# A change to a kernel

A Trainium2 kernel in raw Bass. Each change is traced through the code before it is run; then its result is given, and at the end why.

## The inputs

From the reference program:

~~~python
kernel_name = 'mk_conv_preact_d2_conv_nchw256_r4_79ef8e'
~~~

The reference program's inputs, by name, type and shape:

~~~text
x: float32 [8, 64, 16, 16]
L0_conv_Wq: float32 [64, 64]
L0_conv_Wk: float32 [64, 64]
L0_conv_Wv: float32 [64, 64]
L0_conv_off_w: float32 [144, 64, 3, 3]
L0_conv_off_b: float32 [144]
L0_conv_attn_w: float32 [72, 64, 3, 3]
L0_conv_attn_b: float32 [72]
L0_conv_Wo: float32 [64, 64]
L1_conv_p1_w: float32 [32, 64, 3, 3]
L1_conv_p1_b: float32 [32]
L1_conv_p2_w: float32 [32, 64, 3, 3]
L1_conv_p2_b: float32 [32]
L1_conv_p_w: float32 [64, 32, 3, 3]
L1_conv_p_gn_g: float32 [64]
L1_conv_p_gn_b: float32 [64]
L1_conv_c1_w: float32 [64, 64, 1, 1]
L1_conv_gn1_g: float32 [64]
L1_conv_gn1_b: float32 [64]
L1_conv_c2_w: float32 [64, 64, 3, 3]
L1_conv_c2_b: float32 [64]
~~~

## The kernel

This version passes the check below. Parts that the changes do not touch are left out, as marked.

~~~python
from contextlib import ExitStack
import numpy as np
import concourse.bass as bass
from concourse import mybir
ALU = mybir.AluOpType
ACT = mybir.ActivationFunctionType
F32 = mybir.dt.float32
F32R = mybir.dt.float32r
I32 = mybir.dt.int32
AX_X = mybir.AxisListType.X
N, C, H, W = 8, 64, 16, 16
HEADS, KS = 8, 3
K2 = KS * KS
HD = C // HEADS
CD = 32
P = 128
HALF = N // 2
DUO = 2
HW = H * W
PW = W + 2
NCH = 3 * K2 * HEADS
KHW = K2 * HEADS * W
EPS = 1e-5
LO_ROW = 32
STEP = 0.5 * (W - 1) * (2.0 / W)
CHUNKS = ((0, 2), (2, 4), (6, 4), (10, 4), (14, 2))
NC = len(CHUNKS)
XM = 4
CKM = K2 * XM * HEADS
CXM = XM * HEADS
CVM = XM * C
CONV_BANKS = ((1,), (0, 1), (0, 1), (0, 1), (0,))
WIN = 2
ND = 2 * WIN + 1
# ... lines 35 to 47 stand in the diff
WARM_LOAD, WARM_START, WARM_CHUNK = 14, 18, (0, 0, 0, 16, 10)
WARM_IN = (5, 4, 0)
PARTS = 3
G0, G_IN, G_C1, G_P, NORMS = 0, 1, 3, 5, 7
C_GT = 0
# ... lines 53 to 55 left out
C_ID = C_RAMP + 2 * W - 1
NCONST = C_ID + P
def shape_constants():
# ... lines 59 to 61 left out
    same_group = (i[:, None] % C) // 2 == (i[None, :] % C) // 2
    c[:, C_GB:C_GB + P] = 0.5 * (same_group & (i[:, None] // C == i[None, :] // C))
    c[:, C_GD:C_GD + P] = c[:, C_GB:C_GB + P] * np.where(i[:, None] == i[None, :], 1, -1)
    for half in range(2):
        c[:, C_GT + half * P:C_GT + (half + 1) * P] = 0.5 * (same_group & (i[:, None] // C == half))
    c[:, C_RAMP:C_RAMP + 2 * W - 1] = np.arange(1 - W, W)
    return c
def build(nc, x, consts, w_off, w_v, off_bias, w_o, w12, b12, wp, wc1, wc2, vecs, out):
    with ExitStack() as ctx:
        def sb(name, shape, dt=F32):
            return ctx.enter_context(nc.sbuf_tensor(name, shape, dt))
        def sem(name):
# ... lines 74 to 80 stand in the diff
        wp_s = sb("wp_s", [P, K2, 2, C])
        w_v_s = sb("w_v_s", [P, C])
        bias_s = sb("bias_s", [P, NCH])
        bias_r = sb("bias_r", [P, NCH], F32R)
# ... lines 85 to 97 stand in the diff
        edge = sb("edge", [P, CKM])
        vmin = sb("vmin", [P, NC])
        vfar_sum = sb("vfar_sum", [P, NC])
        vflag = sb("vflag", [P, 2, NC])
        vtotal = sb("vtotal", [1, 1])
        vcount = sb("vcount", [1, 1], I32)
# ... lines 104 to 109 stand in the diff
        hat_flat = hat[:, :, :, :].rearrange("p b d s -> p (b d s)")
        fdist = hat_flat[:, 0:2 * KHW].rearrange("p (a k q) -> p a k q", a=2, k=K2)
        fprod = hat_flat[:, 2 * KHW:3 * KHW].rearrange("p (k q) -> p k q", k=K2)
        fpart = hat_flat[:, 3 * KHW:3 * KHW + W * C].rearrange("p (x c) -> p x c", c=C)
        far_sum = prod[:, 0:W * C].rearrange("p (x c) -> p x c", c=C)
        far_t = prod[:, W * C:2 * W * C].rearrange("p (j q) -> p j q", q=P)
        vec_s = sb("vec_s", [P, 5])
        b12_s = sb("b12_s", [P, 1])
        bn = sb("bn", [P, NORMS, HALF, 6])
        mv = sb("mv", [P, NORMS, HALF, 2])
        sq = sb("sq", [P, NORMS, N])
        ab = sb("ab", [P, NORMS, 4, N])
        half_pow = sb("half_pow", [P, N])
        x1 = sb("x1", [P, HALF, HW])
        neg_b = sb("neg_b", [P, 1])
        w_raw = prod[:, 0:K2 * NCH].rearrange("p (t q) -> p t q", q=NCH)
        with ExitStack() as conv_scope:
            def conv_sb(name, shape, dt=F32R):
                return conv_scope.enter_context(nc.sbuf_tensor(name, shape, dt))
            g_t = conv_sb("g_t", [C, PW, PW, N], F32)
            g_pair = conv_sb("g_pair", [P, PW, PW, N])
            g_cross = conv_sb("g_cross", [P, PW, PW, N])
            w_pair = conv_sb("w_pair", [P, 2 * KS, NCH])
            w_v_pair = conv_sb("w_v_pair", [P, C])
            w_v_cross = conv_sb("w_v_cross", [P, C])
# ... lines 135 to 142 stand in the diff
        g2 = sb("g2", [P, HALF, PW, PW])
        u_flat = u[:, :, :, :].rearrange("p k x h -> p (k x h)")
        res, x1_b = (u_flat[:, i * HALF * HW:(i + 1) * HALF * HW].rearrange("p (n q) -> p n q", q=HW)
                     for i in range(2))
        psum = ctx.enter_context(nc.psum_tensor("bank", [P, 8, 512], F32))
        bank = [psum[:, i, :] for i in range(8)]
        comb_bank, cell_bank, y0_banks = bank[4], bank[5], bank[6:8]
# ... lines 150 to 157 left out
        v_zero = sem("v_zero")
        w_high = sem("w_high")
        w_pair_ready = sem("w_pair_ready")
        w_split = sem("w_split")
# ... lines 162 to 164 left out
        step = sem("step")
        stats_in = sem("stats_in")
        stats_ps = sem("stats_ps")
        var_ready = sem("var_ready")
        rstd_ready = sem("rstd_ready")
        norm_ready = sem("norm_ready")
        g_zero = sem("g_zero")
        g_ready = sem("g_ready")
# ... lines 173 to 185 stand in the diff
        cell_ps = sem("cell_ps")
        part_ready = sem("part_ready")
        part_used = sem("part_used")
        flag_in = sem("flag_in")
        flag_ps = sem("flag_ps")
# ... lines 191 to 213 left out
        far_v0 = sem("far_v0")
# ... lines 215 to 222 left out
        v_dram = nc.dram_tensor("v_rows", [P + 2 * (H - 1) * N, W * C], F32, kind="Internal").ap()
# ... lines 224 to 226 left out
        lo, hi = slice(0, C), slice(C, P)
        def inner(tile, n0, n, part=slice(0, P)):
            return tile[part, n0:n0 + n, 1:H + 1, 1:W + 1]
        def rows_cols(ap):
            return ap.rearrange("p (y x) -> p y x", x=W)
        def pair_stats(s):
            b, q = {G_IN: (5, 0), G_IN + 1: (4, 0), G_C1: (2, HW), G_C1 + 1: (6, HW), G_P: (0, HW),
                    G_P + 1: (4, HW)}[s]
            return bank[b][:, q:q + 3 * DUO]
        def cell_blocks(c, g):
# ... lines 237 to 248 stand in the diff
        @block.sync
        def _(sp):
            sp.dma_start(x_b[lo, :, :], x_d[0:HALF].rearrange("n c p -> c n p")).then_inc(ld_x[0], 16)
            sp.dma_start(cst[:, 0:C_GB], consts[:, 0:C_GB]).then_inc(ld_gt, 16)
            sp.dma_start(w_raw[lo], w_off).then_inc(ld_w0[1], 16)
            sp.wait_ge(bias_zero, 1)
            for row in (0, LO_ROW):
                sp.dma_start(bias_s[row:row + 1, :], off_bias).then_inc(ld_w0[2], 16)
            for rows in (lo, hi):
                sp.dma_start(w_v_s[rows, :], w_v).then_inc(ld_w0[0], 16)
            sp.dma_start(w_o_s[:, :], w_o).then_inc(ld_w0[3], 16)
# ... lines 260 to 270 stand in the diff
                sp.dma_start(wc1_s[rows, :], wc1).then_inc(ld_c, 16)
                sp.dma_start(wc2_s[rows, :, :], wc2).then_inc(ld_c, 16)
            sp.wait_ge(wp_zero, 1)
            for half in range(2):
                for k in range(2):
                    rows = slice(half * C + k * CD, half * C + (k + 1) * CD)
                    sp.dma_start(wp_s[rows, :, k, :], wp).then_inc(ld_wp, 16)
            sp.wait_ge(flag_sb, 1)
            count = sp.value_load(vcount[0:1, 0:1], min_val=0, max_val=2 * NC * P)
            with sp.If(count > 0):
                sp.wait_ge(far_row_done, 1)
                pad = (H - 1) * N
                flat = vfar[:, 0:W, :].rearrange("p x c -> p (x c)")
# ... lines 284 to 290 stand in the diff
                    sp.dma_start(vfar[:, PADX:PADX + W, :].rearrange("p x c -> p (x c)"),
                                 v_dram[bass.ds(k * N, P), :]).then_inc(far_v, 16)
            for n in range(0, HALF, 2):
                sp.wait_ge(res_ready, n + 1)
                for half, rows in enumerate((lo, hi)):
                    sp.dma_start(out_d[n, half], res[rows, n, :]).then_inc(stored, 16)
            sp.wait_ge(stored, 2 * 16 * HALF)
        @block.gpsimd
        def _(pool):
# ... lines 300 to 306 left out
            nc.gpsimd.memset(v[:, :, :, :], 0.0).then_inc(v_zero, 1)
            pool.wait_ge(zeroed, 2)
            nc.gpsimd.tensor_tensor(pow_out[:, :], ones[:, :], half_pow[:, 0:1], ALU.pow).then_inc(pow_warm, 1)
            def rstd(s, cols):
                pool.wait_ge(var_ready, s + 1)
                nc.gpsimd.tensor_tensor(ab[:, s, 2, 0:cols], ab[:, s, 1, 0:cols], half_pow[:, 0:cols],
                                        ALU.pow).then_inc(rstd_ready, 1)
            rstd(G0, N)
            pool.wait_ge(rstd_ready, 1)
            pool.wait_ge(w_high, 3)
# ... lines 317 to 324 stand in the diff
            nc.gpsimd.memset(keep[:, :].rearrange("p (r i) -> p r i", i=W)[:, :, W - 1:W], 0.0)
            for padded in (g1, pooled, g2):
                last = nc.gpsimd.memset(padded[:, :, :, :], 0.0)
            last.then_inc(borders, 1)
            for s in range(G_IN, NORMS):
                rstd(s, DUO)
        DVE_IMAGES = 6
        def image_parts(n):
            rows = (lo, hi)[n // HALF]
            return (g_t[:, 1:W + 1, 1:H + 1, n].rearrange("p x y -> p y x"), rows_cols(x_b[rows, n % HALF, :]),
                    ab[rows, G0, 2, n:n + 1], ab[rows, G0, 3, n:n + 1])
        @block.scalar
        def _(act):
            act.dma_start(x_b[hi, :, :], x_d[HALF:N].rearrange("n c p -> c n p")).then_inc(ld_x[1], 16)
            act.dma_start(w_raw[hi], w_off).then_inc(ld_w0[1], 16)
            act.wait_ge(zeroed, 1)
            nc.scalar.activation(warm[:, :], ones[:, :], ACT.Sigmoid)
            act.wait_ge(ld_w0[1], 32)
            act.wait_ge(zeroed, 2)
            nc.scalar.activation(w_pair[hi, 0::2, :], w_raw[hi, 1::KS, :], ACT.Copy).then_inc(w_high, 1)
            nc.scalar.activation(w_cross[:, :, :], w_raw, ACT.Copy).then_inc(w_high, 1)
            act.wait_ge(g_zero, 1)
            act.wait_ge(norm_ready, 1)
            for n in range(DVE_IMAGES, N):
                to, image, scale, shift = image_parts(n)
                nc.scalar.activation(to, image, ACT.Identity, bias=shift, scale=scale).then_inc(g_ready, 1)
            def copy_high(r):
                act.wait_ge(g_high, r + 1)
                xa, xb = RANGES[r]
                xl = max(xa, 1)
                nc.scalar.activation(g_pair[hi, xl - 1:xb - 1], g_pair[lo, xl:xb], ACT.Copy)
                nc.scalar.activation(g_cross[hi, xa:xb], g_pair[lo, xa:xb], ACT.Copy).then_inc(g_copied, 1)
            act.wait_ge(ld_w0[2], 32)
            nc.scalar.activation(bias_r[:, :], bias_s[:, :], ACT.Copy).then_inc(w_high, 1)
            copy_high(0)
            copy_high(1)
            def copy_values():
# ... lines 362 to 371 stand in the diff
                if c == 0:
                    for j in range(2):
                        last = nc.scalar.activation(u[:, :, x0 + j, :],
                                                    bank[1 + j][:, j * NCH:(j + 1) * NCH].rearrange(
                                                        "p (k h) -> p k h", h=HEADS), ACT.Copy)
                for b, k in enumerate(CONV_BANKS[c] if c else ()):
                    xa = x0 + 2 * b
                    last = nc.scalar.activation(u[:, :, xa:xa + 2, :].rearrange("p k x h -> p x k h"),
# ... lines 380 to 406 stand in the diff
                if c:
                    act.wait_ge(cell_ps, len(GROUPS) * (c - 1) + g + 1)
                nc.scalar.activation(cell_t[0:size, b0:b0 + n, :],
                                     bank_ps[0:size, 0:n * P].rearrange("p (b q) -> p b q", q=P),
                                     ACT.Copy).then_inc(cell_ts, 1)
            def evacuate(c):
                x0, w = CHUNKS[c]
                act.wait_ge(part_used, ND * (c + 1))
                nc.scalar.activation(comb_t[:, x0 // 2:(x0 + w) // 2, :],
                                     comb_bank[:, 0:w * C].rearrange("p (j q) -> p j q", q=P),
# ... lines 417 to 439 stand in the diff
            def branches(g):
                act.wait_ge(r12_ps, g + 1)
                both = pair_banks(R12_BANK[g])
                if g:
                    act.wait_ge(scanned, 1)
                nc.scalar.activation(r12[:, 1], both[hi], ACT.Relu, bias=b12_s[hi, 0:1]).then_inc(r12_ready, 1)
                if g:
                    act.wait_ge(scanned, 2)
                nc.scalar.activation(r12[:, 0].rearrange("p r (x y) -> p r y x", y=H),
                                     both[lo].rearrange("p r (y x) -> p r y x", x=W), ACT.Relu,
                                     bias=b12_s[lo, 0:1]).then_inc(r12_ready, 1)
            def affine_c(g):
                act.wait_ge(norm_ready, g + 2)
                for r in range(2):
                    last = nc.scalar.activation(c_aff[:, DUO * g + r, :], pair_banks(C1_BANK[g])[:, r],
                                                ACT.Identity, bias=ab[:, G_C1 + g, 3, r:r + 1],
                                                scale=ab[:, G_C1 + g, 2, r:r + 1])
                last.then_inc(caff_ready, 1)
            def second_input(g):
                n = DUO * g
                act.wait_ge(pre_ready, n + 1)
                nc.scalar.activation(inner(g2, n, 1)[:, 0], rows_cols(pre[:, n, :]), ACT.Relu,
                                     bias=ab[:, G_P + g, 3, 0:1]).then_inc(g2_ready, 1)
            act.wait_ge(ld_vec, 32)
            act.wait_ge(x1_ready, 1)
            nc.scalar.activation(x1_b, x1[:, :, :], ACT.Identity, bias=vec_s[:, 4:5]).then_inc(x1_b_ready, 1)
# ... lines 466 to 471 left out
            for n in range(1, HALF, 2):
                act.wait_ge(res_ready, n + 1)
                for half, rows in enumerate((lo, hi)):
                    act.dma_start(out_d[n, half], res[rows, n, :]).then_inc(stored, 16)
        @block.vector
        def _(ve):
            steps = [0]
            def tick(ins):
                steps[0] += 1
                ins.then_inc(step, 1)
                return steps[0]
            def link(ins):
                ve.wait_ge(step, tick(ins))
            def norm_stats(s, views):
                cols = len(views)
# ... lines 487 to 496 left out
            def variance(s, cols, stat):
# ... lines 498 to 500 left out
                nc.vector.scalar_tensor_tensor(ab[:, s, 1, 0:cols], ab[:, s, 1, 0:cols], EPS, sq[:, s, 0:cols],
                                               ALU.add, ALU.subtract).then_inc(var_ready, 1)
            def pair_variance(s):
# ... lines 504 to 507 left out
                nc.vector.scalar_tensor_tensor(ab[:, s, 1, 0:DUO], means[:, 1], EPS, sq[:, s, 0:DUO],
                                               ALU.add, ALU.add).then_inc(var_ready, 1)
                link(nc.vector.tensor_copy(ab[:, s, 0, 0:DUO], means[:, 0]))
            def affine(s, cols, gamma=None, beta=None, extra=None):
                ve.wait_ge(rstd_ready, s + 1)
                scale, shift = ab[:, s, 2, 0:cols], ab[:, s, 3, 0:cols]
                if gamma is not None:
                    link(nc.vector.tensor_scalar(scale, scale, gamma, None, ALU.mult))
                ins = nc.vector.scalar_tensor_tensor(shift, ab[:, s, 0, 0:cols], -1.0, scale, ALU.mult, ALU.mult)
# ... lines 517 to 520 left out
            def far_displacements():
                def wait(n):
                    ve.wait_ge(far, n)
                def run(base, steps):
                    for j, ins in enumerate(steps):
                        ins().then_inc(far, 1)
                        wait(base + j + 1)
# ... lines 528 to 554 left out
                ve.wait_ge(part_used, ND * NC)
# ... lines 556 to 558 left out
                with ve.Fori(0, FULL) as k:
                    ve.wait_ge(far_v, (k + 1) * 16)
                    base = run(first + k * per_row, row_steps(k))
# ... lines 562 to 571 left out
                for par in range(2):
                    add_input(par, 0, CHUNKS[-1][0] // 2).then_inc(far_added, 1)
                ve.wait_ge(far_added, 2)
            def add_input(par, j0, j1):
                def columns(t):
                    return t[:, :, :].rearrange("p n (y j a) -> p a j y n", a=2, j=W // 2)[:, par, j0:j1]
                return nc.vector.tensor_tensor(columns(x1), y0_banks[par][:, :].rearrange(
                    "p (j y n) -> p j y n", y=H, n=HALF)[:, j0:j1], columns(x_b), ALU.add)
            def residual(c):
                x0, w = CHUNKS[c]
                ve.wait_ge(y0_ps, c + 1)
                for par in range(2):
                    last = add_input(par, x0 // 2, (x0 + w) // 2)
                return last
# ... lines 586 to 588 left out
            norm_stats(G0, [x_b[:, n, :] for n in range(HALF)])
            variance(G0, N, bank[7][:, 0:2 * N])
# ... lines 591 to 594 left out
            affine(G0, N)
            ve.wait_ge(norm_ready, 1)
            ve.wait_ge(g_zero, 1)
            for n in range(DVE_IMAGES):
                to, image, scale, shift = image_parts(n)
                nc.vector.tensor_scalar(to, image, scale, shift, ALU.mult, ALU.add).then_inc(g_ready, 1)
            ve.wait_ge(g_ready, N)
            for r, (xa, xb) in enumerate(RANGES):
                nc.vector.tensor_copy(g_pair[lo, xa:xb], g_t[:, xa:xb]).then_inc(g_high, 1)
                ve.wait_ge(g_high, r + 1)
                nc.vector.tensor_tensor(g_cross[lo, xa:xb], g_t[:, xa:xb], g_pair[lo, xa:xb].bitcast(F32),
                                        ALU.subtract).then_inc(g_low, 1)
                if r == 0:
                    ve.wait_ge(w_high, 2)
                    nc.vector.tensor_tensor(w_cross[hi, :, :], w_raw[hi], w_cross[hi, :, :].bitcast(F32),
                                            ALU.subtract).then_inc(w_split, 1)
# ... lines 611 to 613 left out
            nc.vector.tensor_tensor(w_v_cross[hi, :], w_v_s[hi, :], w_v_cross[hi, :].bitcast(F32),
                                    ALU.subtract).then_inc(w_pair_ready, 1)
            applied = [0]
            def chunk(c):
                x0, w = CHUNKS[c]
# ... lines 619 to 688 stand in the diff
                nc.vector.tensor_scalar(vflag[:, 1, :], vfar_sum[:, :], 0.0, None, ALU.is_gt).then_inc(flag_in, 1)
            last_made = [0]
            for c in range(NC):
                chunk(c)
                last_made[0] = steps[0]
            ve.wait_ge(flag_sb, 1)
            count = ve.value_load(vcount[0:1, 0:1], min_val=0, max_val=2 * NC * P)
            with ve.If(count > 0):
                far_displacements()
            residual(NC - 1).then_inc(x1_ready, 1)
            def x1_stats(g):
                norm_stats(G_IN + g, [x1[:, DUO * g + j, :] for j in range(DUO)])
            def first_input(g):
                s = G_IN + g
                ve.wait_ge(rstd_ready, s + 1)
                for j in range(DUO):
                    n = DUO * g + j
                    nc.vector.tensor_scalar(inner(g1, n, 1)[:, 0], rows_cols(x1[:, n, :]), ab[:, s, 0, j:j + 1],
                                            ab[:, s, 2, j:j + 1], ALU.subtract, ALU.mult).then_inc(g1_ready, 1)
# ... lines 708 to 716 left out
            nc.vector.tensor_scalar(neg_b[:, :], vec_s[:, 4:5], -1.0, None, ALU.mult).then_inc(neg_ready, 1)
# ... lines 718 to 720 left out
            def reverse(ap):
                n = ap.ap[-1][1]
                return bass.AP(ap.tensor, ap.offset + n - 1, [ap.ap[0], [-1, n]])
            def pools(g):
                for k, b in enumerate((1, 0)):
                    ve.wait_ge(r12_ready, 2 * g + k + 1)
                    nc.vector.tensor_tensor_scan(reverse(maxima[:, b].rearrange("p r q -> p (r q)")),
                                                 reverse(keep[:, :]),
                                                 reverse(r12[:, b].rearrange("p r q -> p (r q)")), 0.0,
                                                 ALU.mult, ALU.max).then_inc(scanned, 1)
                ve.wait_ge(scanned, 2 * (g + 1))
                for r, rows in enumerate((lo, hi)):
                    nc.vector.tensor_tensor(pooled[rows, g, 1:H + 1, 1:W + 1],
                                            maxima[:, 0, r].rearrange("p (x y) -> p y x", y=H),
                                            rows_cols(maxima[:, 1, r]), ALU.add).then_inc(pooled_ready, 1)
# ... lines 736 to 740 left out
            def both_branches(g):
# ... lines 742 to 745 left out
                for r in range(2):
                    nc.vector.scalar_tensor_tensor(pre[:, DUO * g + r, :], pair_banks(P_BANK[g])[:, r],
                                                   ab[:, s, 2, r:r + 1], c_aff[:, DUO * g + r, :], ALU.mult,
                                                   ALU.add).then_inc(pre_ready, 1)
                n = DUO * g + 1
                ve.wait_ge(pre_ready, n + 1)
                nc.vector.tensor_scalar(inner(g2, n, 1)[:, 0], rows_cols(pre[:, n, :]), ab[:, s, 3, 1:2], 0.0,
                                        ALU.add, ALU.max).then_inc(g2_half, 1)
            def results(g):
                ve.wait_ge(o_ps, g + 1)
                for k in range(DUO):
                    n = DUO * g + k
                    nc.vector.scalar_tensor_tensor(res[:, n, :], pair_banks(OUT_BANK[g])[:, k], neg_b[:, 0:1],
                                                   x1_b[:, n, :], ALU.max, ALU.add).then_inc(res_ready, 1)
# ... lines 760 to 778 left out
        def _(pe):
# ... lines 780 to 802 left out
            def values():
# ... lines 804 to 806 left out
                for x in range(W):
                    for src, w in ((g_pair, w_v_pair), (g_cross, w_v_cross)):
                        last = nc.tensor.matmul(bank[4 + x // 4][:, (x % 4) * P:(x % 4 + 1) * P].rearrange(
                            "p (a c) -> p a c", c=C), src[:, x + 1, 1:H + 1, :].rearrange("p y n -> p (y n)"),
                            w[:, :].unsqueeze(1).to_broadcast([P, 2, C]), start=(src is g_pair),
                            stop=(src is g_cross))
                last.then_inc(v_ps, 1)
            def column_ps(c, j):
                if c == 0:
                    return bank[1 + j][:, j * NCH:(j + 1) * NCH]
                return bank[CONV_BANKS[c][j // 2]][:, (j % 2) * NCH:(j % 2 + 1) * NCH]
            def pair_taps(c, j):
                x = CHUNKS[c][0] + j
                if j == 0:
                    last_column = min(sum(CHUNKS[c]) + 2, PW - 1)
                    ranges = 1 + sum(xb <= last_column for _, xb in RANGES)
# ... lines 823 to 830 left out
            def cross_taps(c, j):
                x = CHUNKS[c][0] + j
                for t in range(K2):
# ... lines 834 to 837 left out
                if j == CHUNKS[c][1] - 1:
                    last.then_inc(off_ps, 1)
            def conv_column(c, j):
                pair_taps(c, j)
                cross_taps(c, j)
            def tap_sum(c, g):
# ... lines 844 to 850 stand in the diff
                        last = nc.tensor.matmul(out_ps[0:size, b * P:(b + 1) * P], prod[:, at:at + size], ident,
                                                start=(b == 0 and t == 0), stop=(b == n - 1 and t == K2 - 1),
# ... lines 853 to 871 stand in the diff
                        last = nc.tensor.matmul(comb_bank[:, j * P:(j + 1) * P], part[:, n % PARTS, d, j * P:(j + 1) * P], ident,
                                                start=(m == 0 and d == 0 and j == 0),
                                                stop=(m == ND - 1 and d == nd - 1 and j == w // 2 - 1),
                                                is_transpose=True)
                last.then_inc(part_used, 1)
            def project(out_banks, src, j0, j1, done):
                for par in range(2):
                    rows = slice(par * C, (par + 1) * C)
                    for half in range(2):
                        last = nc.tensor.matmul(
                            out_banks[par][half * C:(half + 1) * C, j0 * C:j1 * C], w_o_s[rows, :],
                            src[rows, j0:j1, :].rearrange("p j (y n) -> p j y n", n=N)[
                                :, :, :, half * HALF:(half + 1) * HALF], start=True, stop=True)
                last.then_inc(done, 1)
            def y0(c):
                x0, w = CHUNKS[c]
                pe.wait_ge(comb_ts, c + 1)
                project(y0_banks, comb_t, x0 // 2, (x0 + w) // 2, y0_ps)
            pe.wait_ge(w_high, 2)
            pe.wait_ge(w_pair_ready, 2)
            pe.wait_ge(ld_cst, 16)
            for j in range(CHUNKS[0][1]):
                pair_taps(0, j)
            pe.wait_ge(w_high, 3)
# ... lines 896 to 907 stand in the diff
                for k in range(BEFORE[c]):
                    conv_column(*pending.pop(0))
                if WARM_CHUNK[c]:
                    pe.wait_ge(u_ready, NC)
                    keep_warm(WARM_CHUNK[c], bank[0][:, :])
# ... lines 913 to 923 stand in the diff
                                     vflag[:, :, :].rearrange("p a c -> p (a c)"), start=True,
                                     stop=True).then_inc(flag_ps, 1)
                for m in range(ND):
                    if m < BETWEEN[c]:
                        conv_column(*pending.pop(0))
                    if c == NC - 1 and m == ND - 1:
                        pe.wait_ge(flag_sb, 1)
                        count = pe.value_load(vcount[0:1, 0:1], min_val=0, max_val=2 * NC * P)
                    row_sum(c, m)
            y0(NC - 1)
            with pe.If(count > 0):
                pe.wait_ge(far_ts, 1)
                for j in range(W // 2):
                    last = nc.tensor.transpose(bank[j // 4][:, (j % 4) * P:(j % 4 + 1) * P],
# ... lines 938 to 940 left out
                project(y0_banks, far_t, 0, W // 2, far_y)
            keep_warm(WARM_IN[0], bank[0][:, :])
            group_mean(G_IN)
            keep_warm(WARM_IN[1], bank[0][:, :])
            group_mean(G_IN + 1)
            keep_warm(WARM_IN[2], bank[0][:, :])
            def image(ap):
                return ap.rearrange("p (y x) -> p y x", x=W)
            def window(tile, rows, n, t):
                ky, kx = t // KS, t % KS
                return tile[rows, n, ky:ky + H, kx:kx + W]
            def branch_conv(g, between):
                for t in range(K2):
                    if t in between:
                        group_mean(between[t])
                    for r, rows in enumerate((lo, hi)):
                        for b in range(2):
                            for k in range(2):
                                cols = slice(b * C + k * CD, b * C + (k + 1) * CD)
                                last = nc.tensor.matmul(image(bank[R12_BANK[g] + r][cols, 0:HW]),
                                                        w12_s[rows, t, b * CD:(b + 1) * CD],
                                                        window(g1, rows, DUO * g + k, t),
# ... lines 963 to 1016 left out
        both = _np.concatenate([_np.moveaxis(off, 2, 0), attn])
# ... lines 1018 to 1040 left out
~~~

## The check

Each version is built for the chip and then run in the instruction-level simulator with its race detector on. The run must end, and the outputs must be finite and agree with the reference within bounds. A version can fail by a data race, a semaphore race, a deadlock, NaN or inf, wrong values, a read of memory that it has not written, or a refusal by the build. The simulator fills memory that was never written with NaN and refuses most reads of bytes that still belong to an earlier tile.

## Change 1, to the kernel above

~~~diff
--- before.py
+++ after.py
@@ -35,13 +35,16 @@
 PADX = W - 1
 VW = W + 2 * PADX
 FULL = 2 * (W - 1) + 1
-DX = [1, 2, 2, 2, 1]
-ROWS = (2, 1, 3, 0, 4)
-CELL0 = {2: 0, 1: 5, 3: 10, 0: 15, 4: 18}
+DYS = (0, -1, 1, -2, 2)
+STEPS_X = ((-2, 4), (-2, 4), (-2, 4), (-1, 2), (-1, 2))
+BASES = (-2, -2, -2, -1, -1)
+STEP0 = (0, 4, 8, 12, 14)
+BASE0 = 16
 CELLS = 21
-GROUPS = ((0, 8, 2), (8, 15, 3), (15, 18, 4))
-OWN_ROW = 4
-APPLY = (4, 2, 1, 3, 0)
+GROUPS = ((0, 8, 2), (8, 16, 5))
+TERMS = (5, 4, 4, 4, 4)
+VCOLS = W + 3
+D_PIECES = ((1, 9), (9, 18))
 RANGES = ((0, 5), (5, 9), (9, PW))
 BEFORE = (0, 1, 2, 0, 0)
 BETWEEN = (3, 2, 2, 0, 0)
@@ -74,7 +77,6 @@
             return ctx.enter_context(nc.semaphore(name))
         cst = sb("cst", [P, NCONST])
         x_b = sb("x_b", [P, HALF, HW])
-        x_t = sb("x_t", [C, N, HW])
         w12_s = sb("w12_s", [P, K2, C])
         wc1_s = sb("wc1_s", [P, C])
         wc2_s = sb("wc2_s", [P, K2, C])
@@ -85,13 +87,13 @@
         ones_r = sb("ones_r", [P, P], F32R)
         u = sb("u", [P, 3 * K2, W, HEADS])
         mod = sb("mod", [P, K2, W, HEADS])
-        beyond = sb("beyond", [P, 2 * CKM])
+        dist = sb("dist", [P, 2 * CKM])
         hat = sb("hat", [P, 2, ND, 2 * CKM])
-        wy = sb("wy", [P, ND, CKM])
         prod = sb("prod", [P, CELLS * CKM])
-        cell_t = sb("cell_t", [P, 5, P])
-        cell = sb("cell", [P, 3, CXM])
-        v = sb("v", [P, ND, W + 2 * WIN, C])
+        cell_t = sb("cell_t", [P, 4, P])
+        cell = sb("cell", [P, ND, CXM])
+        v = sb("v", [P, ND, VCOLS, C])
+        dv = sb("dv", [P, ND, VCOLS, C])
         part = sb("part", [P, PARTS, ND, CVM])
         comb_t = sb("comb_t", [P, W // 2, P])
         w_o_s = sb("w_o_s", [P, C])
@@ -104,6 +106,7 @@
         ones = sb("ones", [P, 1])
         warm = sb("warm", [P, 1])
         pow_out = sb("pow_out", [P, 1])
+        lo_rows = slice(0, C)
         vfar = part[:, :, :, :].rearrange("p b d s -> p (b d s)")[:, 0:VW * C].rearrange("p (x c) -> p x c", c=C)
         fmove = sb("fmove", [P, 1])
         fcell = sb("fcell", [P, W * HEADS])
@@ -135,8 +138,8 @@
             w_cross = conv_sb("w_cross", [P, K2, NCH])
         g1 = sb("g1", [P, HALF, PW, PW])
         keep = sb("keep", [C, DUO * HW])
-        r12 = x_t[:, 0:HALF, :].rearrange("p (b r) q -> p b r q", b=2)
-        maxima = x_t[:, HALF:N, :].rearrange("p (b r) q -> p b r q", b=2)
+        r12, maxima = (v[lo_rows, i].rearrange("p x c -> p (x c)")[:, 0:HALF * HW].rearrange(
+            "p (b r q) -> p b r q", b=2, r=2) for i in range(2))
         pooled = sb("pooled", [P, 2, PW, PW])
         c_aff = x_b
         pre = comb_t[:, :, :].rearrange("p j q -> p (j q)").rearrange("p (n q) -> p n q", q=HW)
@@ -173,13 +176,15 @@
         v_ps = sem("v_ps")
         v_ready = sem("v_ready")
         v_moved = [sem(f"v_moved{i}") for i in range(ND)]
+        dv_zero = sem("dv_zero")
+        dv_ready = sem("dv_ready")
+        dv_moved = [[sem(f"dv_moved{i}_{k}") for i in range(ND)] for k in range(len(D_PIECES))]
         off_ps = sem("off_ps")
         u_ready = sem("u_ready")
         mod_ready = sem("mod_ready")
         dist_done = sem("dist_done")
         far_test = sem("far_test")
         hat_ready = sem("hat_ready")
-        hat_used = sem("hat_used")
         prod_ready = sem("prod_ready")
         tap_ps = sem("tap_ps")
         cell_ts = sem("cell_ts")
@@ -237,12 +242,16 @@
             q0, q1, _ = GROUPS[g]
             cols = (q1 - q0) * CHUNKS[c][1] * HEADS
             n = -(-cols // P)
-            return n, cols // n, 2 * g, bank[(2, 3, 2)[g]]
+            return n, cols // n, 2 * g, bank[(2, 3)[g]]
+        def group_ps(c, g):
+            q0, q1, _ = GROUPS[g]
+            n = (q1 - q0) * CHUNKS[c][1] * HEADS
+            return bank[3][:, 2 * P:2 * P + n] if g else cell_bank[:, 0:n]
         def cells_ps(c, i):
             cx = CHUNKS[c][1] * HEADS
-            if CELL0[i] >= GROUPS[-1][0]:
-                return bank[3][:, 2 * P:2 * P + 3 * cx]
-            return cell_bank[:, CELL0[i] * cx:(CELL0[i] + 5) * cx]
+            g = 0 if STEP0[i] < GROUPS[0][1] else 1
+            q = STEP0[i] - GROUPS[g][0]
+            return group_ps(c, g)[:, q * cx:(q + STEPS_X[i][1]) * cx]
         R12_BANK, C1_BANK, P_BANK, OUT_BANK = (0, 4), (2, 6), (0, 4), (2, 6)
         def pair_banks(b):
             return psum[:, b:b + 2, 0:HW]
@@ -260,11 +269,20 @@
             sp.dma_start(cst[:, C_GB:], consts[:, C_GB:]).then_inc(ld_cst, 16)
             sp.dma_start(vec_s[:, :], vecs).then_inc(ld_vec, 16)
             sp.dma_start(b12_s[:, :], b12).then_inc(ld_vec, 16)
-            sp.wait_ge(v_ready, 1)
-            for i in (4, 1, 3, 0):
-                d = (i - WIN) * N
-                dst, src = (slice(0, P - d), slice(d, P)) if d > 0 else (slice(-d, P), slice(0, P + d))
-                sp.dma_start(v[dst, i, WIN:WIN + W, :], v[src, WIN, WIN:WIN + W, :]).then_inc(v_moved[i], 16)
+            def row_parts(i):
+                d = DYS[i] * N
+                return (slice(0, P - d), slice(d, P)) if d > 0 else (slice(-d, P), slice(0, P + d))
+            sp.wait_ge(v_ready, 4)
+            for i in range(1, ND):
+                dst, src = row_parts(i)
+                at = -BASES[i]
+                sp.dma_start(v[dst, i, at:W, :], v[src, 0, 2:2 + W - at, :]).then_inc(v_moved[i], 16)
+            sp.wait_ge(dv_zero, 1)
+            for k, (xa, xb) in enumerate(D_PIECES):
+                sp.wait_ge(dv_ready, k + 1)
+                for i in range(1, ND):
+                    dst, src = row_parts(i)
+                    sp.dma_start(dv[dst, i, xa:xb, :], dv[src, 0, xa:xb, :]).then_inc(dv_moved[k][i], 16)
             for rows in (lo, hi):
                 for b in range(2):
                     sp.dma_start(w12_s[rows, :, b * CD:(b + 1) * CD], w12[b]).then_inc(ld_w12, 16)
@@ -284,7 +302,7 @@
                 sp.dma_start(v_dram[0:pad, :], flat[0:pad, :]).then_inc(far_v0, 16)
                 sp.dma_start(v_dram[pad + P:, :], flat[0:pad, :]).then_inc(far_v0, 16)
                 sp.dma_start(v_dram[pad:pad + P, :],
-                             v[:, WIN, WIN:WIN + W, :].rearrange("p x c -> p (x c)")).then_inc(far_v0, 16)
+                             v[:, 0, 2:2 + W, :].rearrange("p x c -> p (x c)")).then_inc(far_v0, 16)
                 sp.wait_ge(far_v0, 48)
                 with sp.Fori(0, FULL) as k:
                     sp.wait_ge(far_row_done, k + 1)
@@ -317,8 +335,15 @@
             row = slice(LO_ROW, LO_ROW + 1)
             nc.gpsimd.tensor_tensor(bias_r[row, :], bias_s[row, :], bias_r[row, :].bitcast(F32),
                                     ALU.subtract).then_inc(w_split, 1)
+            nc.gpsimd.memset(dv[:, :, :, :], 0.0).then_inc(dv_zero, 1)
             pool.wait_ge(w_split, 2)
             nc.gpsimd.memset(wp_s[:, :, :, :], 0.0).then_inc(wp_zero, 1)
+            pool.wait_ge(v_zero, 1)
+            pool.wait_ge(dv_zero, 1)
+            for k, (xa, xb) in enumerate(((0, 9), (9, 18))):
+                pool.wait_ge(v_ready, 2 * (k + 1))
+                nc.gpsimd.tensor_tensor(dv[:, 0, xa:xb, :], v[:, 0, xa + 1:xb + 1, :], v[:, 0, xa:xb, :],
+                                        ALU.subtract).then_inc(dv_ready, 1)
             pool.wait_ge(off_ps, NC)
             nc.gpsimd.memset(keep[:, :], 1.0).then_inc(keep_ready, 1)
             pool.wait_ge(keep_ready, 1)
@@ -362,10 +387,9 @@
                 act.wait_ge(v_zero, 1)
                 act.wait_ge(v_ps, 1)
                 for b in range(4):
-                    last = nc.scalar.activation(v[:, WIN, WIN + 4 * b:WIN + 4 * (b + 1), :],
-                                                bank[4 + b][:, :].rearrange("p (x q) -> p x q", q=P)[:, :, 0:C],
-                                                ACT.Copy)
-                last.then_inc(v_ready, 1)
+                    nc.scalar.activation(v[:, 0, 2 + 4 * b:2 + 4 * (b + 1), :],
+                                         bank[4 + b][:, :].rearrange("p (x q) -> p x q", q=P)[:, :, 0:C],
+                                         ACT.Copy).then_inc(v_ready, 1)
             def copy_offsets(c):
                 x0 = CHUNKS[c][0]
                 act.wait_ge(off_ps, c + 1)
@@ -380,27 +404,45 @@
                                                 bank[k][:, 0:2 * NCH].rearrange("p (x k h) -> p x k h", x=2, h=HEADS),
                                                 ACT.Copy)
                 last.then_inc(u_ready, 1)
-            def distances(c, d0, d1):
+            def sizes(c):
+                w = CHUNKS[c][1]
+                return w, K2 * w * HEADS
+            def functions(c, part, i):
+                w, ck = sizes(c)
+                return hat[:, c % 2, i, part * ck:(part + 1) * ck].rearrange("p (k x h) -> p k x h", x=w, h=HEADS)
+            def displacement(c, part):
                 x0, w = CHUNKS[c]
-                ck = K2 * w * HEADS
+                return u[:, part * K2:(part + 1) * K2, x0:x0 + w, :]
+            def sizes_and_modulation(c):
+                x0, w = CHUNKS[c]
                 xs = slice(x0, x0 + w)
                 act.wait_ge(u_ready, c + 1)
-                if d0 == 0:
-                    nc.scalar.activation(mod[:, :, xs, :], u[:, 2 * K2:, xs, :], ACT.Sigmoid).then_inc(mod_ready, 1)
-                    if c >= 2:
-                        act.wait_ge(hat_used, c - 1)
-                for d in range(d0, d1):
-                    nc.scalar.activation(
-                        hat[:, c % 2, d, 0:2 * ck].rearrange("p (k x h) -> p k x h", x=w, h=HEADS),
-                        u[:, 0:2 * K2, xs, :], ACT.Abs, bias=float(WIN - d), scale=STEP).then_inc(dist_done, 1)
-            def hats(c):
-                ck = K2 * CHUNKS[c][1] * HEADS
-                act.wait_ge(dist_done, ND * (c + 1))
-                nc.scalar.activation(beyond[:, 0:2 * ck], hat[:, c % 2, WIN, 0:2 * ck], ACT.Relu, bias=-float(WIN),
+                nc.scalar.activation(mod[:, :, xs, :], u[:, 2 * K2:, xs, :], ACT.Sigmoid).then_inc(mod_ready, 1)
+                nc.scalar.activation(dist[:, 0:2 * K2 * w * HEADS].rearrange("p (k x h) -> p k x h", x=w, h=HEADS),
+                                     u[:, 0:2 * K2, xs, :], ACT.Abs, scale=STEP).then_inc(dist_done, 1)
+                if c >= 2:
+                    act.wait_ge(prod_ready, ND * (c - 1))
+            def row_distances(c):
+                for i in range(1, ND):
+                    nc.scalar.activation(functions(c, 1, i), displacement(c, 1), ACT.Abs, bias=-float(DYS[i]),
+                                         scale=STEP).then_inc(dist_done, 1)
+            def short_of(c):
+                for i in range(1, ND):
+                    nc.scalar.activation(functions(c, 0, i), displacement(c, 0), ACT.Relu, bias=float(i - 2),
+                                         scale=-STEP).then_inc(dist_done, 1)
+            def row_hats(c):
+                _, ck = sizes(c)
+                act.wait_ge(dist_done, (2 * ND - 1) * c + ND)
+                nc.scalar.activation(hat[:, c % 2, 0, 0:2 * ck], dist[:, 0:2 * ck], ACT.Relu, bias=1.0, scale=-1.0)
+                nc.scalar.activation(hat[:, c % 2, 1:ND, ck:2 * ck], hat[:, c % 2, 1:ND, ck:2 * ck], ACT.Relu,
+                                     bias=1.0, scale=-1.0).then_inc(hat_ready, 1)
+            def steps_x(c):
+                _, ck = sizes(c)
+                act.wait_ge(dist_done, (2 * ND - 1) * (c + 1))
+                nc.scalar.activation(hat[:, c % 2, 1:ND, 0:ck], hat[:, c % 2, 1:ND, 0:ck], ACT.Relu,
+                                     bias=1.0, scale=-1.0).then_inc(hat_ready, 1)
+                nc.scalar.activation(dist[:, 0:2 * ck], dist[:, 0:2 * ck], ACT.Relu, bias=-float(WIN),
                                      accum_out=vfar_sum[:, c:c + 1]).then_inc(far_test, 1)
-                act.wait_ge(far_test, c + 1)
-                nc.scalar.activation(hat[:, c % 2, :, 0:2 * ck], hat[:, c % 2, :, 0:2 * ck], ACT.Relu, bias=1.0,
-                                     scale=-1.0).then_inc(hat_ready, 1)
             def copy_sums(c, g):
                 n, size, b0, bank_ps = cell_blocks(c, g)
                 act.wait_ge(tap_ps, len(GROUPS) * c + g + 1)
@@ -417,23 +459,27 @@
                                      ACT.Copy).then_inc(comb_ts, 1)
             copy_high(2)
             copy_offsets(0)
-            distances(0, 0, ND)
-            hats(0)
+            sizes_and_modulation(0)
+            row_distances(0)
+            row_hats(0)
+            short_of(0)
+            steps_x(0)
             copy_values()
             copy_offsets(1)
-            distances(1, 0, 1)
+            sizes_and_modulation(1)
             for c in range(NC):
                 if c:
                     evacuate(c - 1)
                     if c + 1 < NC:
-                        distances(c + 1, 0, 1)
-                for g in range(len(GROUPS)):
-                    copy_sums(c, g)
-                    if c + 1 < NC:
-                        distances(c + 1, g + 1, g + 2)
+                        sizes_and_modulation(c + 1)
+                copy_sums(c, 0)
                 if c + 1 < NC:
-                    distances(c + 1, ND - 1, ND)
-                    hats(c + 1)
+                    row_distances(c + 1)
+                copy_sums(c, 1)
+                if c + 1 < NC:
+                    row_hats(c + 1)
+                    short_of(c + 1)
+                    steps_x(c + 1)
                 if c + 2 < NC:
                     copy_offsets(c + 2)
             evacuate(NC - 1)
@@ -619,70 +665,79 @@
                 cx = w * HEADS
                 ck = K2 * cx
                 cv = w * C
+                cells = prod[:, 0:K2 * CELLS * cx].rearrange("p (k q s) -> p q k s", k=K2, s=cx)
+                bases = slice(BASE0, BASE0 + ND)
                 def product(i):
-                    nd, d0, q0 = 2 * DX[i] + 1, WIN - DX[i], CELL0[i]
+                    at, n = STEPS_X[i]
+                    base = cells[:, BASE0 + i:BASE0 + i + 1]
                     return nc.vector.tensor_tensor(
-                        prod[:, 0:K2 * CELLS * cx].rearrange("p (k q s) -> p q k s", k=K2, s=cx)[:, q0:q0 + nd],
-                        hat[:, c % 2, d0:d0 + nd, 0:ck].rearrange("p d (k s) -> p d k s", s=cx),
-                        wy[:, i:i + 1, 0:ck].rearrange("p d (k s) -> p d k s", s=cx).to_broadcast([P, nd, K2, cx]),
-                        ALU.mult)
-                def apply(i):
-                    nd = 2 * DX[i] + 1
+                        cells[:, STEP0[i]:STEP0[i] + n],
+                        hat[:, c % 2, at + 3:at + 3 + n, 0:ck].rearrange("p d (k s) -> p d k s", s=cx),
+                        base.to_broadcast([P, n, K2, cx]), ALU.mult)
+                def weighted(to, tile, i, xa, n, stride, weights):
+                    v0 = tile[:, i, xa:xa + w, :]
+                    moved = bass.AP(v0.tensor, v0.offset, [v0.ap[0], [stride, n], [HD, cx], [1, HD]])
+                    return nc.vector.tensor_tensor(to.rearrange("p d (q e) -> p d q e", e=HD), moved,
+                                                   weights.unsqueeze(3).to_broadcast([P, n, cx, HD]), ALU.mult)
+                def next_part():
                     n = applied[0]
                     applied[0] += 1
-                    if c == 0:
-                        if i == WIN:
-                            ve.wait_ge(v_ready, 1)
-                        else:
-                            ve.wait_ge(v_moved[i], 16)
                     if n >= PARTS:
                         ve.wait_ge(part_used, n - PARTS + 1)
-                    if i == OWN_ROW:
-                        ve.wait_ge(step, own_sum)
-                        weights = cell[:, 0:nd, 0:cx]
-                    else:
-                        last_group = CELL0[i] >= GROUPS[-1][0]
-                        ve.wait_ge(cell_ps, len(GROUPS) * c + (3 if last_group else 2))
-                        weights = cells_ps(c, i).rearrange("p (d q) -> p d q", d=nd)
-                    xa = x0 + WIN - DX[i]
-                    v0 = v[:, i, xa:xa + w, :]
-                    moved = bass.AP(v0.tensor, v0.offset, [v0.ap[0], [C, nd], [HD, cx], [1, HD]])
-                    nc.vector.tensor_tensor(part[:, n % PARTS, 0:nd, 0:cv].rearrange("p d (q e) -> p d q e", e=HD),
-                                            moved, weights.unsqueeze(3).to_broadcast([P, nd, cx, HD]),
-                                            ALU.mult).then_inc(part_ready, 1)
-                ve.wait_ge(hat_ready, c + 1)
+                    return part[:, n % PARTS, :, 0:cv]
+                def apply_bases():
+                    if c == 0:
+                        ve.wait_ge(v_ready, 4)
+                        for i in range(1, ND):
+                            ve.wait_ge(v_moved[i], 16)
+                    to = next_part()
+                    ve.wait_ge(step, base_sum)
+                    weighted(to, v, 0, x0, ND, VCOLS * C, cell[:, :, 0:cx]).then_inc(part_ready, 1)
+                def apply_steps(rows):
+                    to = next_part()
+                    d = 0
+                    for i in rows:
+                        if c == 0 and i == 0:
+                            ve.wait_ge(dv_ready, len(D_PIECES))
+                        if i and c in (0, 2):
+                            ve.wait_ge(dv_moved[c // 2][i], 16)
+                        ve.wait_ge(cell_ps, len(GROUPS) * c + (1 if STEP0[i] < GROUPS[0][1] else 2))
+                        at, n = STEPS_X[i]
+                        last = weighted(to[:, d:d + n], dv, i, x0 + at + 2, n, C,
+                                        cells_ps(c, i).rearrange("p (d q) -> p d q", d=n))
+                        d += n
+                    last.then_inc(part_ready, 1)
+                ve.wait_ge(hat_ready, 2 * c + 1)
                 ve.wait_ge(mod_ready, c + 1)
                 if c:
                     ve.wait_ge(step, last_made[0])
-                made_wy = tick(nc.vector.tensor_tensor(
-                    wy[:, :, 0:ck].rearrange("p d (k q) -> p d k q", k=K2),
-                    hat[:, c % 2, :, ck:2 * ck].rearrange("p d (k q) -> p d k q", k=K2),
+                made_bases = tick(nc.vector.tensor_tensor(
+                    cells[:, bases], hat[:, c % 2, :, ck:2 * ck].rearrange("p d (k s) -> p d k s", s=cx),
                     mod[:, :, x0:x0 + w, :].rearrange("p k x h -> p k (x h)").unsqueeze(1).to_broadcast(
                         [P, ND, K2, cx]), ALU.mult))
-                nc.vector.tensor_tensor_reduce(out=edge[:, 0:ck], in0=hat[:, c % 2, WIN, 0:ck],
-                                               in1=hat[:, c % 2, WIN, ck:2 * ck], scale=1.0, scalar=2.0,
+                nc.vector.tensor_tensor_reduce(out=edge[:, 0:ck], in0=hat[:, c % 2, 0, 0:ck],
+                                               in1=hat[:, c % 2, 0, ck:2 * ck], scale=1.0, scalar=2.0,
                                                op0=ALU.add, op1=ALU.min, accum_out=vmin[:, c:c + 1])
-                ve.wait_ge(step, made_wy)
-                for i in ROWS[:-1]:
+                ve.wait_ge(step, made_bases)
+                ve.wait_ge(hat_ready, 2 * c + 2)
+                for i in range(ND):
                     product(i).then_inc(prod_ready, 1)
-                product(OWN_ROW).then_inc(hat_used, 1)
-                ve.wait_ge(hat_used, c + 1)
                 if c == NC - 1:
+                    ve.wait_ge(prod_ready, ND * NC)
                     window_test()
-                q0 = CELL0[OWN_ROW]
-                own_sum = tick(nc.vector.tensor_reduce(
-                    cell[:, :, 0:cx],
-                    prod[:, 0:K2 * CELLS * cx].rearrange("p (k q s) -> p q s k", k=K2, s=cx)[:, q0:q0 + 3], AX_X,
-                    ALU.add))
-                for m, i in enumerate(APPLY[:-1]):
-                    if c and m == ND - 2:
-                        residual(c - 1)
-                    apply(i)
+                base_sum = tick(nc.vector.tensor_reduce(
+                    cell[:, :, 0:cx], cells[:, bases].rearrange("p q k s -> p q s k"), AX_X, ALU.add))
+                apply_bases()
+                apply_steps((0,))
+                apply_steps((1,))
+                if c:
+                    residual(c - 1)
+                apply_steps((2,))
                 if c == NC - 1:
                     ve.wait_ge(flag_ps, 1)
                     link(nc.vector.tensor_reduce(vtotal[:, :], bank[1][0:1, 0:2 * NC], AX_X, ALU.add))
                     nc.vector.tensor_copy(vcount[:, :], vtotal[:, :]).then_inc(flag_sb, 1)
-                apply(APPLY[-1])
+                apply_steps((3, 4))
             def window_test():
                 ve.wait_ge(far_test, NC)
                 nc.vector.tensor_scalar(vflag[:, 0, :], vmin[:, :], 0.0, None, ALU.is_le)
@@ -844,7 +899,7 @@
                 q0, _, rows = GROUPS[g]
                 n, size, _, out_ps = cell_blocks(c, g)
                 cx = CHUNKS[c][1] * HEADS
-                pe.wait_ge(prod_ready, (len(ROWS) - 1) * c + rows)
+                pe.wait_ge(prod_ready, ND * c + rows)
                 for b in range(n):
                     for t in range(K2):
                         at = (t * CELLS + q0) * cx + b * size
@@ -853,19 +908,16 @@
                                                 is_transpose=True)
                 last.then_inc(tap_ps, 1)
             def cells_back(c, g):
-                q0, q1, _ = GROUPS[g]
                 n, size, b0, _ = cell_blocks(c, g)
-                cx = CHUNKS[c][1] * HEADS
                 pe.wait_ge(cell_ts, len(GROUPS) * c + g + 1)
-                out_ps = cells_ps(c, 0) if g == len(GROUPS) - 1 else cell_bank[:, q0 * cx:q1 * cx]
+                out_ps = group_ps(c, g)
                 for b in range(n):
                     last = nc.tensor.transpose(out_ps[:, b * size:(b + 1) * size], cell_t[0:size, b0 + b, :],
                                                cst[0:size, C_ID:C_ID + size])
                 last.then_inc(cell_ps, 1)
             def row_sum(c, m):
-                w, i = CHUNKS[c][1], APPLY[m]
+                w, nd = CHUNKS[c][1], TERMS[m]
                 n = ND * c + m
-                nd = 2 * DX[i] + 1
                 pe.wait_ge(part_ready, n + 1)
                 for d in range(nd):
                     for j in range(w // 2):
@@ -896,12 +948,10 @@
             pe.wait_ge(w_split, 2)
             for j in range(CHUNKS[0][1]):
                 cross_taps(0, j)
-            conv_column(1, 0)
-            conv_column(1, 1)
             values()
-            conv_column(1, 2)
-            conv_column(1, 3)
-            pe.wait_ge(v_ready, 1)
+            for j in range(CHUNKS[1][1]):
+                conv_column(1, j)
+            pe.wait_ge(v_ready, 4)
             pe.wait_ge(ld_w0[3], 16)
             pending = [(c, j) for c in range(2, NC) for j in range(CHUNKS[c][1])]
             for c in range(NC):
@@ -913,11 +963,9 @@
                 tap_sum(c, 0)
                 tap_sum(c, 1)
                 cells_back(c, 0)
-                tap_sum(c, 2)
-                cells_back(c, 1)
-                cells_back(c, 2)
                 if c:
                     y0(c - 1)
+                cells_back(c, 1)
                 if c == NC - 1:
                     pe.wait_ge(flag_in, 1)
                     nc.tensor.matmul(bank[1][0:1, 0:2 * NC], ones[:, :],
~~~

### Trace

1. Hunks in order.
- Constants: `DYS`, `STEPS_X`, `BASES`, `STEP0`, `BASE0`, two `GROUPS`, `TERMS`, `VCOLS` = 19, `D_PIECES`.
- Buffers: `x_t`, `wy`, `beyond` go; `dist`, `dv` come; `cell_t` has 4 blocks, `cell` 5 rows, `v` 19 columns; `lo_rows`; `r12` and `maxima` alias `v` rows 0, 1.
- Semaphores: `dv_zero`, `dv_ready`, `dv_moved` added, `hat_used` removed.
- `cell_blocks`, `group_ps`, `cells_ps`: banks 2, 3, 5.
- SP: row shifts of `v` and `dv`; far path reads `v[:, 0, 2:18]`.
- GpSimd: memset of `dv`, two subtractions.
- ScalarE: `v_ready` per copy; new distance, hat and step activations; new order.
- VectorE `chunk`: bases into `prod` cells 16 to 20, products, reduce, `apply_bases`, `apply_steps`.
- TensorE: `prod_ready` counts, `cells_back`, `TERMS`, `values()` earlier, `y0` before `cells_back(c, 1)`.

2. Shapes. At w = 4, cx = 32: group 0 has 256 columns, n = 2, size 128, blocks 0 and 1, bank 2; group 1 uses blocks 2 and 3, bank 3 columns 0:256, and `group_ps` bank 3 columns 256:512, exactly the bank's end. `dv` columns for i = 0 at x0 = 14, w = 2: start 14, last 14 + 3 + 1 = 18, inside 19; start 0 at chunk 0. `r12` needs 1024 of 1216 elements. SBUF grows by 24,320 for `dv` less 480 bytes in `v`... corrected: `v` shrinks 5·64·4 = 1,280; `x_t` frees 8,192, `wy` 5,760, `cell_t` 512, `cell` adds 256: net about +8.8 KB per partition. The total cannot be formed.

3. `prod_ready` and `hat_ready`. Five increments per chunk; `tap_sum` waits 5c + 2 (rows 0, 1 are cells 0 to 7) and 5c + 5. `hat_ready` gets two per chunk; VectorE waits 2c + 1 and 2c + 2. `sizes_and_modulation(c)` waits `prod_ready` 5(c − 1), all products of chunk c − 2, before `hat` slot c % 2 is rewritten; the `edge` reduce precedes those products. `dist_done` gets 1 + 4 + 4 = 9 per chunk; `row_hats` waits 9c + 5, `steps_x` 9(c + 1). The counts agree.

4. `v_ready`. Four increments, all from ScalarE, whose queue the Trainium skill's PSUM page calls strict FIFO. GpSimd piece 0 reads `v[:, 0, 0:10]` after 2 copies (columns 2 to 9, with 0, 1 from the memset under `v_zero`); piece 1 reads 9 to 18 after 4. Both are covered. The subtractions wait `dv_zero`, so the memset is complete.

5. SP shifts. `v[dst, i, at:W]` with at = 2 copies 14 columns from source columns 2:16; at = 1 copies 15 from 2:17. `apply_bases` reads columns 0 to 15 of each row, after `v_moved[i]`. Each `dv_moved[k][i]` has one DMA. Chunk 0 reads `dv` up to column 4, chunk 1 (x0 = 2, w = 4) up to 2 + 3 + 3 = 8, inside piece (1, 9); chunk 2 waits piece 1 with `dv_moved[1][i]`. Column 0 and 18 and the unshifted partitions hold memset zeros, reached through `dv_ready` 2 at c = 0, i = 0.

6. The removed wait `ve.wait_ge(hat_used, c + 1)`. It stood before the reduce over `prod`. Now the reduce reads `cells[:, bases]`, written by `made_bases` and ordered by `ve.wait_ge(step, made_bases)`. The products write cells 0 to 15 only, so the reduce needs no product. For `window_test`, `vmin` is written before the products, and `ve.wait_ge(prod_ready, ND * NC)` replaces the lost wait. The next chunk's `made_bases` overwrites cells read by products and the reduce; `ve.wait_ge(step, last_made[0])` covers `base_sum`, which follows them. Products of chunk c + 1 overwrite cells read by `tap_sum(c, 1)`: `apply_steps((2,))` waited `cell_ps` 2c + 2, which TensorE raises after those matmuls, in program order.

7. PSUM banks. Bank 5: `apply_steps((0,))` reads it after `cell_ps` 2c + 1; `cells_back(c, 1)` now writes bank 3 only. Bank 3: ScalarE reads 0:256 in `copy_sums(c, 1)`, finished by `cell_ts` before `cells_back(c, 1)` writes 256:512; VectorE reads there end before `part_ready` 5c + 5, and `tap_sum(c + 1, 1)` follows `row_sum(c, 4)`. Banks 6, 7: `residual(c - 1)` waits `y0_ps` c and ends before `apply_steps((2,))` raises `part_ready`, which TensorE passes before `y0(c)`. No overlap is left.

8. ScalarE neighbours: `dist`. One buffer now serves every chunk. `row_hats` reads `dist[:, 0:2 * ck]` with no increment on that instruction. `steps_x` waits `dist_done` 9(c + 1), then its last activation overwrites `dist` in place; the `short_of` increments come after the `row_hats` read, so FIFO order with the wait covers this pair. The next pair: that in-place write raises `far_test`, and the old `act.wait_ge(far_test, c + 1)` is removed. The next write is the Abs in `sizes_and_modulation(c + 1)`. For c = 0, between them stand `copy_values`, `copy_offsets(1)` and `act.wait_ge(u_ready, 2)`, raised by a copy issued after the in-place write, so the order holds. For c = 1: `steps_x(1)`, `copy_offsets(2)`, `evacuate(0)`, then `u_ready` 3. For `steps_x(2)`: `copy_offsets(3)`, `u_ready` 4. For `steps_x(3)`, in trip c = 2: `copy_offsets(4)`, `u_ready` 5. Each pair has an own-engine wait on a later instruction.

9. `row_hats` writes in place `hat[..., 1:ND, ck:2ck]` after `dist_done` 9c + 5. `short_of` writes `hat[..., 1:ND, 0:ck]`, disjoint from it and from row 0. Slot reuse across different ck is behind the `prod_ready` wait.

10. Deadlock. ScalarE `copy_sums(0, 0)` needs `tap_ps`, which needs products of chunk 0, available without later ScalarE work. `y0(c - 1)` needs `comb_ts` c from `evacuate(c - 1)`, issued before `copy_sums(c, 0)`. `apply_steps((2,))` needs part slot 0 (`part_used` n − 2) from `row_sum(c, 0)`, after `cells_back(c, 1)`, which needs only `cell_ts`. GpSimd waits `v_ready` before `off_ps`; SP waits `wp_zero`, raised before the subtractions. No cycle.

11. `r12`, `maxima` over `v`. `branches` writes `v[0:64, 0]` after `r12_ps`, late in TensorE's order. Readers: VectorE `apply_bases` (before `part_ready`), SP DMAs (awaited through `v_moved`), GpSimd (through `dv_ready`), the far DMA (`far_v0`, `far_v`, then VectorE). All precede through VectorE.

12. Values. Row 0: base column x0 is position x − 2. Step i is relu(1 − relu(i − 2 − s)): i = 1 is 1 for s ≥ −1 and 0 at s = −2, but for s past the threshold it stays 1, the needed clamp(s + 2, 0, 1). i = 4 gives clamp(s − 1, 0, 1). `dv[x0 + d]` is v(x − 1 + d) − v(x − 2 + d), a telescoping sum giving linear interpolation. Row 1, at = 2: column j holds position j − 2, matching. Row 3, at = 1: column j holds position j − 1; steps use `hat` rows 2, 3, clamp(s + 1), and `dv` start x0 + 1, v(x) − v(x − 1). Consistent. Where |sx| > 1 with row ±2 active, both |sx| and |sy| exceed 1, `vmin` reaches 0 and the far path runs; its body is left out. `TERMS` 5, 4, 4, 4, 2 + 2 match the written `part` rows.

13. Weighing. No certain fault was found. The riskiest access is the reuse of `dist`, closed by `act.wait_ge(u_ready, c + 1)` and `act.wait_ge(dist_done, (2 * ND - 1) * (c + 1))`. Open risks are the unformed SBUF total and the unseen far path. The forecast is a pass.

Verdict before the run: it passes the check (chance of passing: 66 in 100).

### Result

The version failed with a data race.

~~~text
RaceCondition: Serialization hazard (Pool instruction with Q7 core 0 writing SBUF partitions 32-47 then Pool instruction with Q7 core 2 writing SBUF partitions 32-47): the earlier instruction is Pool instruction #16 and engine Pool is only synchronized with Pool instructions through #15 when the current instruction issues; two Q7 cores both reading, or both writing, the same 16 SBUF partitions at the same time can corrupt data and hang the Pool engine (seen on trn2 hardware). Make the Pool engine wait for the earlier instruction's completion before it issues the current one.
Earlier instruction:
I-152 :  PL TensorTensor wait:S[w_high]>=3 out=[dt.float32r@bias_r_set+6912:[[216, 1], [1, 216]]] in=[dt.float32@bias_s_set+6912:[[216, 1], [1, 216]], dt.float32@bias_r_set+6912:[[216, 1], [1, 216]]] op=AluOpType.subtract  update:S[w_split]++1
Current instruction:
I-153 :  PL Memset out=[dt.float32@dv_set:[[6080, 128], [1, 6080]]] mode=Const constant=0  update:S[dv_zero]++1
~~~

## Trying a fix

The message names two Pool instructions with no wait between them. Instruction #16, I-152, is the subtraction on `bias_r[row, :]` with `row = slice(LO_ROW, LO_ROW + 1)`: its operands start at partition 32, so Q7 core 0 serves partitions 32-47. The current one, I-153, is the new `nc.gpsimd.memset(dv[:, :, :, :], 0.0)`; it starts at partition 0, so core 2 serves partitions 32-47. Pool is synchronized only through #15. Before the change `pool.wait_ge(w_split, 2)` stood directly behind the subtraction; the change put the `dv` memset in front of it. The repair is to order the memset after the completion of #16. `w_split` gets one increment there and one from VectorE's `w_cross` subtraction, so the count 2 includes #16; moving the memset behind that existing wait needs no new semaphore. The other printed Pool instructions after it start at partition 0.

~~~diff
--- before.py
+++ after.py
@@ -336,6 +336,6 @@
             nc.gpsimd.tensor_tensor(bias_r[row, :], bias_s[row, :], bias_r[row, :].bitcast(F32),
                                     ALU.subtract).then_inc(w_split, 1)
+            pool.wait_ge(w_split, 2)
             nc.gpsimd.memset(dv[:, :, :, :], 0.0).then_inc(dv_zero, 1)
-            pool.wait_ge(w_split, 2)
             nc.gpsimd.memset(wp_s[:, :, :, :], 0.0).then_inc(wp_zero, 1)
             pool.wait_ge(v_zero, 1)
~~~

Behind `pool.wait_ge(w_split, 2)` the subtraction at partition 32 has completed, and the `dv` and `wp_s` memsets both start at partition 0, so each core keeps its own partitions. No count changes. VectorE raises its `w_split` increment without needing `dv`, so no cycle arises; SP and the Pool subtractions still wait for `dv_zero`. The remaining risk is a second fault hidden by the first, in the `dist` reuse, the left-out waits or the far path; a pass is the likelier outcome. Chance of passing: 80 in 100.

The patched version passed the check.

The pass confirms that the moved wait puts the completion of the row subtraction before the `dv` memset, so the patch cures the hazard. The patched version was not run on a chip. Since `w_split` at 2 also counts VectorE's increment, the memset now also waits for VectorE's `w_cross` subtraction; a count of 1 could be met by VectorE alone. That `w_split` has only these two increments cannot be read off the printed lines alone, since some are left out; the race detector's pass agrees with it. The change is kept whole, and the printed Pool code shows no second place to mend.

## Why change 1 failed

Two GpSimd instructions that both write, or both read, the same 16 partitions through different Q7 cores need a completion wait between them, even on different tensors. In the passing kernel `pool.wait_ge(w_split, 2)` supplied it. The Trainium skill's GPSIMD Engine Reference says that consecutive Pool instructions are no barrier between cores. The message reports corruption and hangs seen on trn2 (this kernel was not run on a chip).

The trace in hindsight. No step visited the GpSimd neighbours of the new memset. Step 1 lists "GpSimd: memset of `dv`, two subtractions". Step 4 looks only forward: "The subtractions wait `dv_zero`, so the memset is complete." That is true, but no step looks at the instruction before the memset, which writes another tensor. The neighbour check of step 8 covers ScalarE only, and step 13 then named "the reuse of `dist`" as the riskiest access.

One small error: step 10 says `apply_steps((2,))` "needs part slot 0". With n = 5c + 3 the slot is 0, 2, 1, 0, 2 for c = 0 to 4; the wait on `row_sum(c, 0)` is right. The net growth in step 2 comes to 8,832 bytes, as its "about +8.8 KB" says. The trace named no second fault, and the patched version showed none.

To carry over. When an instruction is inserted into the GpSimd stream, compare its partition range with those of the GpSimd instructions before and after it that no completion wait separates from it, even where the tensors differ. If one of them starts at another partition and the ranges overlap, check that a wait on the completion of the earlier of the two stands between them.
